# A change to a kernel

A Trainium2 kernel in raw Bass. Each change is traced through the code before it is run; then its result is given, and at the end why.

## The inputs

From the reference program:

~~~python
kernel_name = 'mk_gnn_ffn_d1_gnn_r8_d37eb0'
~~~

The reference program's inputs, by name, type and shape:

~~~text
x: float32 [6250, 256]
src: int32 [100000]
dst: int32 [100000]
L0_gnn_W1: float32 [512, 256]
L0_gnn_g1: float32 [512]
L0_gnn_b1: float32 [512]
L0_gnn_W2: float32 [256, 512]
L0_gnn_g2: float32 [256]
L0_gnn_b2: float32 [256]
L0_ffn_W1: float32 [256, 1024]
L0_ffn_b1: float32 [1024]
L0_ffn_Wg: float32 [1024, 8]
L0_ffn_bg: float32 [8]
L0_ffn_Wd: float32 [8, 1024, 256]
L0_ffn_bd: float32 [8, 256]
~~~

## The kernel

This version passes the check below. Parts that the changes do not touch are left out, as marked.

~~~python
from contextlib import ExitStack
import concourse.bass as bass
from concourse import mybir
F32, F16, I32, F32R = mybir.dt.float32, mybir.dt.float16, mybir.dt.int32, mybir.dt.float32r
ACT = mybir.ActivationFunctionType
ALU = mybir.AluOpType
AX = mybir.AxisListType
P = 128
N, C, IC, HID, NEXP, NE = 6250, 256, 512, 1024, 8, 100000
EPS = 1e-5
NT = -(-N // P)
NP_ = NT * P
LAST = N - (NT - 1) * P
KC, KI, KH = C // P, IC // P, HID // P
WIN = 5
NW = N // WIN
# ... lines 17 to 23 stand in the diff
WP = ND * P // HALF
WB = P // HALF * WJ
GPB = WB // 2
OHR = 6
TPG = 18
SLOTS = TPG * P
BT = 6
NBAT = NG * TPG // BT
GR = 6
GOR = 4
XT = 16
ITEMS = NT + -(-NE // (XT * P))
NTE = -(-NE // P)
ROW = 8
NROWS = 12512
EPAD = 800 * P
PADROW = NE // ROW
FAR = 1 << 20
T1SCALE = 2048.0
def gnn_ffn_kernel(nc, x, src, dst, w1t, g1, b1, w2t, g2, b2, fw1, fb1, fwg, fbg, fwd, fbd, out, upto=99):
    with ExitStack() as ctx:
        m = Names()
        m.sem = lambda name: ctx.enter_context(nc.semaphore(name))
        early = ctx.enter_context(ExitStack())
        m.early = []
        def short_sem(name):
            m.early.append(early.enter_context(nc.semaphore(name)))
            return m.early[-1]
        m.short_sem = short_sem
        base = 16512
        def at(name, off, shape, dt):
            return nc.alloc_sbuf_tensor_at(name, shape, dt, offset=base + off)
        R1, R2, R3, R4, R5 = 0, 52224, 102400, 152576, 177664
        END = 229368 - base
        m.at = at
        m.r1, m.r2, m.r3, m.r4, m.r5 = R1, R2, R3, R4, R5
        m.x = at("x_sb", R3, [P, NT, C], F32)
        m.table1 = at("table1", R1, [P, NT, 2 * C], F16)
        m.table2 = at("table2", R2, [P, NT, 2 * C], F16)
        m.agg1 = at("agg1", R2, [P, KC, NP_], F32)
        m.agg2 = at("agg2", R1, [P, KC, NP_], F32)
        m.adj = at("adj", R3, [P, 2, P, NT], F16)
        m.grows = at("grows", R3 + 25088, [P, GR, BT, 2 * C], F16)
        m.oh_g = at("oh_g", R3 + 61952, [P, GOR, BT, P], F16)
        m.tmp_d = at("tmp_d", R3 + 68096, [P, 2, C], F32)
        m.tmp_g = at("tmp_g", R3 + 70144, [P, 2, C], F32)
        m.xrows = at("xrows", R3 + 25088, [P, XT, 2 * C], F16)
        m.oh_x = at("oh_x", R3 + 61952, [P, XT, P], F16)
# ... lines 72 to 76 left out
        take = Place(m, R5)
# ... lines 78 to 80 left out
        m.gsrc = small("gsrc", [NG, TPG], I32)
        m.gloc = small("gloc", [NG, TPG], F32)
        m.id32 = small("id32", [P], F32)
        m.id16 = small("id16", [P], F16)
        m.iota_r = small("iota_r", [P], F16)
        m.iota_k = small("iota_k", [KEYS + 1], F16)
        m.ones = small("ones", [P], F32)
        m.disP = small("disP", [NT], F32)
        m.disA = small("disA", [NT], F32)
        m.dis2 = small("dis2", [NT], F32)
        m.mean = small("mean", [NT], F32)
        m.rstd = small("rstd", [NT], F32)
        m.levels = small("levels", [1], I32)
        m.bstart = small("bstart", [NT + 1], F32)
        m.bstart_i = small("bstart_i", [NT + 1], I32)
        m.row0 = small("row0", [WJ], F32)
        m.w5 = small("w5", [WJ], F32)
        m.bn_g1 = small("bn_g1", [KI], F32)
        m.bn_b1 = small("bn_b1", [KI], F32)
        m.bn_g2 = small("bn_g2", [KC], F32)
        m.bn_b2 = small("bn_b2", [KC], F32)
        m.aff_a1 = small("aff_a1", [KI], F32)
        m.aff_b1 = small("aff_b1", [KI], F32)
        m.scale2 = small("scale2", [1], F32)
        m.sc_col = small("sc_col", [8], F32)
        m.alpha = small("alpha", [KH], F32)
        m.beta = small("beta", [KH], F32)
        m.inv_g = small("inv_g", [1], F32)
        m.b1f = small("b1f", [KH], F32)
        m.reg_base = small("reg_base", [NEXP], F32)
        m.tile_row = small("tile_row", [64], I32)
        m.tile_exp = small("tile_exp", [64], I32)
        m.stats1 = small("stats1", [KI, NSB, 6], F32)
        m.stats2 = m.at("stats2", R5 + take.next - R5 - KI * NSB * 24, [P, KC, NT, 6], F32)
        m.work = take.next
        m.ps = ctx.enter_context(nc.psum_tensor("ps", [P, 8, 512], F32))
        m.src_pad = nc.dram_tensor("src_pad", [EPAD], I32, kind="Internal").ap()
        m.dst_pad = nc.dram_tensor("dst_pad", [EPAD], I32, kind="Internal").ap()
# ... lines 119 to 124 stand in the diff
        args = Names()
        args.x, args.src, args.dst, args.out = x, src, dst, out
        args.w1t, args.g1, args.b1, args.w2t, args.g2, args.b2 = w1t, g1, b1, w2t, g2, b2
        args.fw1, args.fb1, args.fwg, args.fbg, args.fwd, args.fbd = fw1, fb1, fwg, fbg, fwd, fbd
        m.s_align = [m.sem(f"align_{n}") for n in ("dve", "rowi", "edges", "keyw", "keyt")]
        prepare(nc, m, args)
        if upto < 2: return m
        build_table1(nc, m, args)
        early.close()
        m.agg = aggregate_tensors(m)
        aggregate(nc, m, 0, m.table1, m.agg1, m.disA)
        if upto < 3: return m
        linear1(nc, m, args)
        if upto < 4: return m
        linear2(nc, m, args)
        aggregate(nc, m, 1, m.table2, m.agg2, m.disP)
        if upto < 5: return m
        m.gw = gate_weights(m)
        finish_gnn(nc, m, args)
        if upto < 6: return m
        ffn(nc, m, args)
        return m
class Names:
    pass
class Place:
    def __init__(self, m, start):
        self.m, self.next = m, start
    def __call__(self, name, shape, dt):
        size = mybir.dt.size(dt)
        for n in shape[1:]:
            size *= n
        t = self.m.at(name, self.next, shape, dt)
        self.next += -(-size // 32) * 32
        assert self.next <= self.m.end, (name, self.next - self.m.end)
        return t
# ... lines 160 to 202 left out
    t.keyw = m.at(f"keyw_{tag}", off + 2 * wide, [WP, WJ, P], F32)
    t.lowf = m.at(f"lowf_{tag}", off + 3 * wide, [WP, WJ, P], F32)
    t.rowi = m.at(f"rowi_{tag}", off + 4 * wide, [WP, WJ], I32)
    return t
def prepare(nc, m, a):
    NHALF = NTE // 2
    SG, SD = 7, 4
    assert NT % SG == 0
    scales = ffn_scales(m, a)
    off = m.r4
    head_i = m.at("head_i", off, [1, NTE], I32)
    head_f = m.at("head_f", off + 3136, [1, NTE], F32)
    heads = m.at("heads", off + 6272, [P, NTE], F32)
    junk = m.at("junk", off + 9408, [P, 2, NTE], F16)
    junk_a = m.at("junk_a", off + 12544, [P, 2, NTE], F16)
    near = m.at("near", 0, [P, NT, P], I32)
    less = m.at("less", m.r2, [P, NT, P], F16)
    take = Place(m, m.work)
    padt = m.at("padt", m.r1 + 25088, [1, 2, EPAD - NE], I32)
    far_f = take("far_f", [1, P], F32)
    nodes, tcnt, rowf = take("nodes", [P, NT], F32), take("tcnt", [P, NT], F32), take("nrowf", [P, NT], F32)
    rowi = take("nrowi", [P, NT], I32)
    cnt, first = take("cnt", [P, NT], F32), take("first", [P, NT], F32)
    firstT, nextT = take("firstT", [NT, P], F32), take("nextT", [NT, P], F32)
    degT = take("degT", [NT, P], F32)
    degP, nodesm = take("degP", [P, NT], F32), take("nodesm", [P, NT], F32)
    mhalfT = take("mhalfT", [P, P], F32)
    wa = take("win_a", [WP, WJ + 1], F32)
    gdst, gbase = take("gdst", [P, NG, TPG], I32), take("gbase", [P, NG], F32)
    bcnt = take("bcnt", [1, NT], F32)
    wi, wi8 = take("win_i", [WP, WJ], I32), take("win_i8", [WP, WJ], I32)
    wn, wm = take("win_n", [WP, WJ], F32), take("win_m", [WP, 1], F32)
    lv = take("lv", [1, 8], F32)
    st, mv, vare = take("ln_st", [P, NT, 6], F32), take("ln_mv", [P, NT, 2], F32), take("vare", [P, NT], F32)
# ... lines 237 to 243 stand in the diff
    s_wm, s_wmT, s_vare, s_rstd, s_par, s_xtail = S("a_wm"), S("a_wmT"), S("a_vare"), S("a_rstd"), S("a_par"), S("a_xtail")
    with nc.Block() as block:
        @block.sync
        def _(sp):
            with nc.allow_non_contiguous_dma("the first dst of each edge tile"):
                sp.dma_start(head_i[0:1, :], bass.AP(a.dst.tensor, 0, [[P, 1], [P, NTE]])).then_inc(s_heads, 16)
            sp.dma_start(m.dst_pad[0:NE], a.dst).then_inc(s_copy, 16)
            sp.dma_start(m.src_pad[0:NE], a.src).then_inc(s_copy, 16)
            sp.wait_ge(s_pad_mem, 1)
            sp.dma_start(m.src_pad[NE:EPAD].rearrange("(a n) -> a n", a=1), padt[0:1, 0, :]).then_inc(s_pads, 16)
            sp.dma_start(m.dst_pad[NE:EPAD].rearrange("(a n) -> a n", a=1), padt[0:1, 1, :]).then_inc(s_pads, 16)
            sp.dma_start(m.first_dram[NP_:NP_ + P].rearrange("(a n) -> a n", a=1), far_f[0:1, :]).then_inc(s_pads, 16)
            for i in range(6):
                sp.dma_start(m.x[:, 8 * i:8 * i + 8, :],
                             a.x[1024 * i:1024 * (i + 1), :].rearrange("(t p) c -> p t c", p=P)).then_inc(s_x, 16)
            sp.wait_ge(s_xtail, 1)
            sp.dma_start(m.x[:LAST, NT - 1, :], a.x[(NT - 1) * P:N, :]).then_inc(s_x, 16)
            sp.wait_ge(s_copy, 32)
            sp.wait_ge(s_pads, 48)
            for k, pad in enumerate((m.src_pad, m.dst_pad)):
                sp.dma_start(m.edge_rows[:, k * P:(k + 1) * P],
                             bass.AP(pad.tensor, 0, [[ROW, NROWS], [1, P]])).then_inc(s_rows, 16)
            with nc.allow_non_contiguous_dma("batch norm's parameters to partitions"):
                sp.dma_start(m.bn_g1[:, :], a.g1.rearrange("(f p) -> p f", p=P)).then_inc(s_par, 16)
                sp.dma_start(m.bn_b1[:, :], a.b1.rearrange("(f p) -> p f", p=P)).then_inc(s_par, 16)
                sp.dma_start(m.bn_g2[:, :], a.g2.rearrange("(f p) -> p f", p=P)).then_inc(s_par, 16)
                sp.dma_start(m.bn_b2[:, :], a.b2.rearrange("(f p) -> p f", p=P)).then_inc(s_par, 16)
            scales[0](nc, sp)
            sp.wait_ge(s_firstS, 1)
            sp.dma_start(m.first_dram[0:NP_].rearrange("(t p) -> t p", p=P), firstT[:, :]).then_inc(s_fd, 16)
            sp.wait_ge(s_fd, 16)
            sp.dma_start(nextT[:, :], m.first_dram[1:NP_ + 1].rearrange("(t p) -> t p", p=P)).then_inc(s_next, 16)
            with nc.allow_non_contiguous_dma("the first edge of each window and of each block"):
                sp.dma_start(wa[:, :], bass.AP(m.first_dram.tensor, 0, [[HALF, WP], [WIN, WJ + 1]])).then_inc(s_next, 16)
                sp.dma_start(m.bstart[:, :], bass.AP(m.first_dram.tensor, 0, [[0, P], [P, NT + 1]])).then_inc(s_next, 16)
            sp.wait_ge(s_bs, 1)
            for g in range(NG):
                at = sp.value_load(m.bstart_i[0:1, ND + g:ND + g + 1], min_val=0, max_val=NE)
# ... lines 282 to 284 left out
            sp.wait_ge(s_gidx, 32 * NG)
        @block.scalar
        def _(act):
# ... lines 288 to 298 left out
            act.wait_ge(s_near, 16 * NT)
            scales[1](act)
        @block.gpsimd
        def _(pool):
            pool.iota(nodes[:, :], [[P, NT]], base=0, channel_multiplier=1, allow_small_or_imprecise_dtypes=True).then_inc(s_const, 1)
            pool.memset(m.id32[:, :], 0.0).then_inc(s_const, 1)
            pool.memset(m.id16[:, :], 0.0).then_inc(s_const, 1)
            pool.memset(mhalfT[:, :], -0.5).then_inc(s_const, 1)
            pool.wait_ge(s_const, 4)
            for mat in (m.id32, m.id16):
                pool.affine_select(out=mat[:, :], in_=mat[:, :], compare_op=ALU.not_equal, fill=1.0,
                                   base=0, pattern=[[-1, P]], channel_multiplier=1).then_inc(s_const, 1)
            pool.iota(m.iota_r[:, :], [[1, P]], base=0, channel_multiplier=0, allow_small_or_imprecise_dtypes=True).then_inc(s_const, 1)
            pool.iota(m.iota_k[:, :], [[1, KEYS + 1]], base=0, channel_multiplier=0, allow_small_or_imprecise_dtypes=True).then_inc(s_const, 1)
            pool.iota(m.w5[:WP, :], [[WIN, WJ]], base=0, channel_multiplier=HALF, allow_small_or_imprecise_dtypes=True).then_inc(s_const, 1)
            pool.iota(gbase[:, :], [[P, NG]], base=ND * P, channel_multiplier=0, allow_small_or_imprecise_dtypes=True).then_inc(s_const, 1)
            pool.wait_ge(s_copy, 32)
            pool.wait_ge(s_pads, 48)
            for i in range(NT):
                if i % SG == 0:
                    pool.wait_ge(s_nrow, i // SG + 1)
                pool.indirect_dma_start(near[:, i, :], None, m.dst_pad.rearrange("(t p) -> t p", p=P),
                                        bass.IndirectOffsetOnAxis(ap=rowi[:, i:i + 1], axis=0)).then_inc(s_near, 16)
# ... lines 322 to 328 left out
        def _(pe):
            pe.wait_ge(s_headf, 2)
            for k in range(2):
                pe.matmul(m.ps[:, k, 0:NHALF], m.ones[0:1, :], head_f[0:1, k * NHALF:(k + 1) * NHALF],
                          start=True, stop=True).then_inc(s_headp, 1)
            pe.wait_ge(s_const, 6)
            pe.wait_ge(s_first, 1)
            pe.transpose(m.ps[:NT, 2, 0:P], first[:, :], m.id32[:, :]).then_inc(s_firstT, 1)
# ... lines 337 to 343 left out
        def _(dve):
            link = chain_on(m, dve)
            dve.memset(m.ones[:, :], 1.0).then_inc(s_headf, 1)
# ... lines 347 to 351 left out
            dve.tensor_copy(head_f[:, :], head_i[:, :]).then_inc(s_headf, 1)
            dve.wait_ge(s_headp, 2)
            link(dve.tensor_copy(heads[:, :].rearrange("p (k n) -> p k n", k=2), m.ps[:, 0:2, 0:NHALF]))
            dve.wait_ge(s_const, 1)
            dve.tensor_scalar(nodesm[:, :], nodes[:, :], -0.5, None, ALU.add).then_inc(s_heads_b, 1)
            for q in range(NT // SG):
# ... lines 358 to 370 left out
                dve.tensor_copy(rowi[:, g], rowf[:, g]).then_inc(s_nrow, 1)
# ... lines 372 to 380 left out
            dve.wait_ge(s_near, 16 * NT)
            link(dve.tensor_tensor(less[:, :, :], near[:, :, :], nodes[:, :].unsqueeze(2).to_broadcast([P, NT, P]), ALU.is_lt))
            link(dve.tensor_reduce(cnt[:, :], less[:, :, :], AX.X, ALU.add))
            dve.scalar_tensor_tensor(first[:, :], rowf[:, :], float(P), cnt[:, :], ALU.mult, ALU.add).then_inc(s_first, 1)
            dve.wait_ge(s_firstT, 1)
# ... lines 386 to 397 left out
            def levels(dve):
# ... lines 399 to 401 left out
                link(dve.tensor_reduce(lv[:, 1:2], bcnt[:, ND:NT], AX.X, ALU.max))
# ... lines 403 to 407 left out
            def meanwhile(dve):
                levels(dve)
                scales[3](dve)
                dve.wait_ge(s_gidx, 32 * NG)
                link(dve.tensor_tensor(m.gloc[:, :, :], gdst[:, :, :], gbase[:, :].unsqueeze(2).to_broadcast([P, NG, TPG]), ALU.subtract))
            dve.wait_ge(s_rstd, 1)
            dve.wait_ge(s_const, 10)
# ... lines 415 to 417 left out
def build_table1(nc, m, a):
    scale, shift = m.at("t1_scale", m.work, [P, NT], F32), m.at("t1_shift", m.work + 224, [P, NT], F32)
    s_scale, s_xs, s_hi, s_lo = m.sem("b_scale"), m.sem("b_xs"), m.sem("b_hi"), m.sem("b_lo")
    groups = table_groups()
    last = len(groups) - 1
    ours = [g for g in range(last) if g % 4 == 3]
    s_xd, s_out = m.sem("b_xd"), m.sem("b_out")
    with nc.Block() as block:
        @block.gpsimd
        def _(pool):
            for sem in m.early:
                pool.sem_clear(sem)
# ... lines 430 to 445 left out
                    for i in range(t2, t2 + k2):
                        ins = dve.tensor_scalar(m.x[:, i, :], m.x[:, i, :], m.mean[:, i:i + 1], scale[:, i:i + 1], ALU.subtract, ALU.mult)
                    ins.then_inc(s_xd, 1)
                    dve.wait_ge(s_xd, ours.index(g + 2) + 1)
                dve.wait_ge(s_hi, g + 1)
                dve.tensor_tensor(m.table1[:, t0:t0 + k, C:], m.x[:, t0:t0 + k, :], m.table1[:, t0:t0 + k, :C],
                                  ALU.subtract).then_inc(s_lo, 1)
        @block.scalar
        def _(act):
            def normalise(g):
                t0, k = groups[g]
                for i in range(t0, t0 + k):
                    ins = act.activation(m.x[:, i, :], m.x[:, i, :], ACT.Identity, bias=shift[:, i:i + 1], scale=scale[:, i:i + 1])
                ins.then_inc(s_xs, 1)
            act.wait_ge(s_scale, 1)
            normalise(0)
            for g, (t0, k) in enumerate(groups):
                if g < last and g + 1 not in ours:
                    normalise(g + 1)
                if g in ours:
                    act.wait_ge(s_xd, ours.index(g) + 1)
                else:
                    act.wait_ge(s_xs, g + 1 - sum(o < g for o in ours))
                act.activation(m.table1[:, t0:t0 + k, :C], m.x[:, t0:t0 + k, :], ACT.Copy).then_inc(s_hi, 1)
def store_table(sp, m, table, t0, t1, s_out):
    sp.dma_start(m.table_dram[t0 * P:t1 * P, :].rearrange("(t p) c -> p t c", p=P), table[:, t0:t1, :]).then_inc(s_out, 16)
def batches(i):
    return range(NBAT * i // ND, NBAT * (i + 1) // ND) if 0 <= i < ND else range(0)
def finished(i):
    return [n // (TPG // BT) for n in batches(i) if n % (TPG // BT) == TPG // BT - 1]
def window(w):
    half, j = divmod(w, WJ)
    return half, j, min(WIN, HALF - WIN * j)
def aggregate_tensors(m):
# ... lines 480 to 485 stand in the diff
    a.dis, a.item = take("x_dis", [P, 1], F32), take("x_item", [P, 1], F32)
    a.blk, a.prev, a.own = take("x_blk", [P, 1], F32), take("x_prev", [P, 1], F32), take("x_own", [P, 1], F32)
    a.at, a.at_i, a.blk_i = take("x_at", [P, 1], F32), take("x_at_i", [1, 1], I32), take("x_blk_i", [1, 1], I32)
    a.cnt, a.cnt_i, a.end = take("x_cnt", [P, NT], F32), take("x_cnt_i", [P, NT], I32), take("x_end", [P, 2, NT], F32)
    a.first, a.sel, a.pick = take("x_first", [P, NT], F32), take("x_sel", [P, NT], F32), take("x_pick", [P, NT], F32)
    a.tmp = m.tmp_d
    S = m.sem
# ... lines 493 to 498 stand in the diff
    a.x_oh, a.x_mm, a.x_tmp, a.x_tp, a.x_end = S("agg_x_oh"), S("agg_x_mm"), S("agg_x_tmp"), S("agg_x_tp"), S("agg_x_end")
    a.s_stats, a.x_init, a.x_seen = S("agg_stats"), S("agg_x_init"), S("agg_x_seen")
    return a
# ... lines 502 to 508 stand in the diff
        return ND + g
    def again(eng, before, each, after=None):
        nlev = eng.value_load(m.levels[0:1, 0:1], min_val=1, max_val=2)
        with eng.If(nlev > 1):
            before()
            with eng.Fori(0, ITEMS) as n:
                each(eng.snap(n + second * ITEMS))
            if after:
                after()
    def stats(dve, b):
        n = P if b < NT - 1 else LAST
        for h in range(KC):
            last = dve.bn_stats(m.stats2[:, h, b, :], agg[:, h, b * P:b * P + n])
# ... lines 522 to 529 stand in the diff
            dve.tensor_scalar(a.oh_r[:, n % OHR, i, :], m.iota_r[:, :], m.keyrem[:, 1, j, p:p + 1], None, ALU.is_equal)
            last = dve.tensor_scalar(a.oh_k[:, n % OHR, i, :], m.iota_k[:, :], m.keyrem[:, 0, j, p:p + 1], None, ALU.is_equal)
        last.then_inc(a.s_oh, 1)
    def gather_one_hots(dve, n):
        if bat0 + n >= GOR:
            dve.wait_ge(a.s_gused, bat0 + n - GOR + 1)
        g, part = divmod(n, PT)
        for j in range(BT):
            last = dve.tensor_scalar(m.oh_g[:, n % GOR, j, :], m.iota_r[:, :],
                                     m.gloc[:, g, part * BT + j:part * BT + j + 1], None, ALU.is_equal)
        last.then_inc(a.s_goh, 1)
    def v_dense_out(dve, b):
        dve.wait_ge(a.s_dhi, blk0 + b + 1)
        dve.scalar_tensor_tensor(m.tmp_d[:, b % 2, :], m.ps[:, 3 + b % 2, 0:C], dis[:, b:b + 1], m.tmp_d[:, b % 2, :],
                                 ALU.mult, ALU.add).then_inc(a.s_dev, 1)
    def v_gather_out(dve, g):
        b = block_of(g)
        dve.wait_ge(a.s_ghi, gb0 + g + 1)
        dve.scalar_tensor_tensor(m.tmp_g[:, g % 2, :], m.ps[:, 5 + g % 2, 0:C], dis[:, b:b + 1], m.tmp_g[:, g % 2, :],
                                 ALU.mult, ALU.add).then_inc(a.s_gev, 1)
    def v_main(dve):
# ... lines 551 to 557 stand in the diff
                if g == 6 and 0 <= k - 2 < ND:
                    v_dense_out(dve, k - 2)
                if g == 8:
                    for q in finished(k - 2):
                        v_gather_out(dve, q)
                if second and g == 11:
                    if 0 <= k - 3:
                        dve.wait_ge(a.s_dout, blk0 + k - 2)
                        stats(dve, k - 3)
                    for q in finished(k - 3):
                        dve.wait_ge(a.s_gout, gb0 + q + 1)
                        stats(dve, block_of(q))
        if second:
            dve.wait_ge(a.s_dout, blk0 + ND)
            stats(dve, ND - 1)
            for q in finished(ND - 1):
                dve.wait_ge(a.s_gout, gb0 + q + 1)
                stats(dve, block_of(q))
    def v_again(dve):
        def before():
            def link(ins):
                ins.then_inc(a.x_init, 1)
                before.n += 1
                dve.wait_ge(a.x_init, before.n)
            before.n = 18 * second
            dve.wait_ge(a.s_dout, blk0 + ND)
            dve.wait_ge(a.s_gout, gb0 + NG)
            if second:
                dve.wait_ge(a.s_stats, NT)
            link(dve.memset(agg[:, :, :], 0.0))
            link(dve.memset(a.item[:, :], 0.0))
            link(dve.memset(a.prev[:, :], -1.0))
            link(dve.tensor_tensor(a.cnt[:, :], m.bstart[:, 1:NT + 1], m.bstart[:, 0:NT], ALU.subtract))
            link(dve.tensor_scalar(a.cnt[:, :], a.cnt[:, :], float(XT * P - 1), float(XT * P), ALU.add, ALU.max))
# ... lines 592 to 595 left out
            for k in range(6):
# ... lines 597 to 599 left out
                dve.wait_ge(a.x_end, 6 * second + k + 1)
# ... lines 601 to 607 left out
            link(dve.tensor_scalar(a.sel[:, :], a.end[:, 0, :], a.item[:, 0:1], None, ALU.is_le, ALU.add, accum_out=a.blk[:, :]), 1)
            link(dve.tensor_scalar(a.blk[:, :], a.blk[:, :], float(NT - 1), None, ALU.min), 2)
            link(dve.tensor_tensor(a.own[:, :], a.blk[:, :], a.prev[:, :], ALU.not_equal), 3)
            link(dve.tensor_scalar(a.sel[:, :], m.iota_k[:, 0:NT], a.blk[:, 0:1], None, ALU.is_equal), 4)
            link(dve.tensor_tensor(a.pick[:, :], a.sel[:, :], a.first[:, :], ALU.mult), 5)
            link(dve.tensor_reduce(a.at[:, :], a.pick[:, :], AX.X, ALU.add), 6)
            link(dve.scalar_tensor_tensor(a.at[:, :], a.item[:, :], float(XT * P), a.at[:, :], ALU.mult, ALU.add), 7)
            link(dve.tensor_scalar(a.at[:, :], a.at[:, :], float(NE), None, ALU.min), 8)
            link(dve.tensor_tensor(a.pick[:, :], a.sel[:, :], dis[:, :], ALU.mult), 9)
            link(dve.tensor_reduce(a.dis[:, :], a.pick[:, :], AX.X, ALU.add), 10)
            link(dve.tensor_scalar(a.idl[:, :], m.id16[:, :], a.own[:, 0:1], None, ALU.mult), 11)
            link(dve.tensor_copy(a.prev[:, :], a.blk[:, :]), 12)
            link(dve.tensor_scalar(a.item[:, :], a.item[:, :], 1.0, None, ALU.add), 13)
            link(dve.tensor_scalar(a.base[:, :], a.blk[:, :], float(P), None, ALU.mult), 14)
            link(dve.tensor_copy(a.blk_i[:, :], a.blk[0:1, :]), 15)
            link(dve.tensor_copy(a.at_i[:, :], a.at[0:1, :]), 16)
            dve.sem_inc(a.x_at, 1)
            b = dve.value_load(a.blk_i[0:1, 0:1], min_val=0, max_val=NT - 1)
            dve.wait_ge(a.x_idx, it * 32 + 32)
            link(dve.tensor_scalar(a.loc[:, :], a.dst[:, :], a.base[:, 0:1], None, ALU.subtract), 17)
            for j in range(XT):
                last = dve.tensor_scalar(m.oh_x[:, j, :], m.iota_r[:, :], a.loc[:, j:j + 1], None, ALU.is_equal)
            last.then_inc(a.x_oh, 1)
            dve.wait_ge(a.x_mm, it + 1)
            link(dve.tensor_scalar(a.tmp[:, 0, :], m.ps[:, 3, C:2 * C], a.dis[:, 0:1], None, ALU.mult), 18)
            link(dve.scalar_tensor_tensor(a.tmp[:, 0, :], m.ps[:, 3, 0:C], a.dis[:, 0:1], a.tmp[:, 0, :], ALU.mult, ALU.add), 19)
            dve.sem_inc(a.x_tmp, 1)
            dve.wait_ge(a.x_tp, it + 1)
            for h in range(KC):
                cols = bass.ds(b * P, P)
                link(dve.tensor_tensor(agg[:, h, cols], agg[:, h, cols], m.ps[:, 7, h * P:(h + 1) * P], ALU.add), 20 + h)
        def after():
            for b in range(NT):
                stats(dve, b)
# ... lines 642 to 650 stand in the diff
            last = pe.matmul(m.ps[:, n % 3, at:at + keys], a.oh_r[:, n % OHR, i, :], a.oh_k[:, n % OHR, i, 0:keys],
                             start=True, stop=True)
            at += keys
        last.then_inc(a.s_build, 1)
    def gather_batch(pe, n):
        g, part = divmod(n, PT)
        acc = m.ps[:, 5 + g % 2, :]
        if part == 0:
            if gb0 + g >= 2:
                pe.wait_ge(a.s_gev, gb0 + g - 1)
            pe.matmul(acc, m.id16[:, :], table[:, block_of(g), :], start=True, stop=False)
        pe.wait_ge(a.s_gat[n % GR], 16 * BT * (second * uses[n % GR] + n // GR + 1))
        pe.wait_ge(a.s_goh, bat0 + n + 1)
        for j in range(BT):
            last = pe.matmul(acc, m.oh_g[:, n % GOR, j, :], m.grows[:, n % GR, j, :],
                             start=False, stop=part == PT - 1 and j == BT - 1)
        last.then_inc(a.s_gused, 1)
    def turn_dense(pe, b):
        pe.wait_ge(a.s_dev, blk0 + b + 1)
        done = gb0 + sum(len(finished(i)) for i in range(b))
        if done:
            pe.wait_ge(a.s_gout, done)
        if blk0 + b >= 1:
            pe.wait_ge(a.s_dout, blk0 + b)
        for h in range(KC):
            last = pe.transpose(m.ps[:, 7, h * P:(h + 1) * P], m.tmp_d[:, b % 2, h * P:(h + 1) * P], m.id32[:, :])
        last.then_inc(a.s_dtp, 1)
    def turn_gather(pe, g, i):
        pe.wait_ge(a.s_gev, gb0 + g + 1)
        pe.wait_ge(a.s_dout, blk0 + i)
        for h in range(KC):
# ... lines 682 to 699 stand in the diff
                if c == 20:
                    for g in finished(i - 1):
                        turn_gather(pe, g, i)
# ... lines 703 to 709 stand in the diff
        def each(it):
            pe.wait_ge(a.x_at, it + 1)
            pe.sem_inc(a.x_seen, 1)
            b = pe.value_load(a.blk_i[0:1, 0:1], min_val=0, max_val=NT - 1)
            pe.wait_ge(a.x_oh, it + 1)
            pe.wait_ge(a.x_gat, it * (16 * XT) + 16 * XT)
            pe.matmul(m.ps[:, 3, :], a.idl[:, :], table[:, bass.ds(b, 1), :].rearrange("p a c -> p (a c)"), start=True, stop=False)
            for j in range(XT):
                last = pe.matmul(m.ps[:, 3, :], m.oh_x[:, j, :], m.xrows[:, j, :], start=False, stop=j == XT - 1)
            last.then_inc(a.x_mm, 1)
            pe.wait_ge(a.x_tmp, it + 1)
            for h in range(KC):
                last = pe.transpose(m.ps[:, 7, h * P:(h + 1) * P], a.tmp[:, 0, h * P:(h + 1) * P], m.id32[:, :])
            last.then_inc(a.x_tp, 1)
# ... lines 724 to 730 stand in the diff
                       ACT.Copy).then_inc(a.s_adj, 1)
    def a_dense_lo(act, b):
        act.wait_ge(a.s_dense, blk0 + b + 1)
        act.activation(m.tmp_d[:, b % 2, :], m.ps[:, 3 + b % 2, C:2 * C], ACT.Copy, scale=dis[:, b:b + 1]).then_inc(a.s_dhi, 1)
    def a_gather_lo(act, g):
        b = block_of(g)
        act.wait_ge(a.s_gused, bat0 + PT * (g + 1))
        act.activation(m.tmp_g[:, g % 2, :], m.ps[:, 5 + g % 2, C:2 * C], ACT.Copy, scale=dis[:, b:b + 1]).then_inc(a.s_ghi, 1)
    def a_out(act, b, at, s_tp, n, s_out):
        act.wait_ge(s_tp, n)
        act.activation(agg[:, :, b * P:(b + 1) * P], m.ps[:, 7, at:at + C].rearrange("p (h d) -> p h d", h=KC),
                       ACT.Copy).then_inc(s_out, 1)
    def a_main(act):
        for k in range(ND + 2):
            for g in range(GPB):
                if g == 0 and 0 <= k - 2 < ND:
                    a_dense_lo(act, k - 2)
# ... lines 748 to 754 stand in the diff
                if g == 7:
                    for q in finished(k - 2):
                        a_out(act, block_of(q), C, a.s_gtp, gb0 + q + 1, a.s_gout)
    def p_main(pool):
        for n in range(NBAT):
            g, part = divmod(n, PT)
            if bat0 + n >= GR:
                pool.wait_ge(a.s_gused, bat0 + n - GR + 1)
            for j in range(BT):
                pool.indirect_dma_start(m.grows[:, n % GR, j, :], None, m.table_dram,
                                        bass.IndirectOffsetOnAxis(ap=m.gsrc[:, g, part * BT + j:part * BT + j + 1], axis=0)
                                        ).then_inc(a.s_gat[n % GR], 16)
    def p_again(pool):
        def each(it):
            pool.wait_ge(a.x_idx, it * 32 + 32)
            pool.sem_inc(a.x_seen, 1)
            for j in range(XT):
# ... lines 772 to 777 stand in the diff
            sp.sem_inc(a.x_seen, 1)
            at = sp.value_load(a.at_i[0:1, 0:1], min_val=0, max_val=NE)
            for to, pad in ((a.src, m.src_pad), (a.dst, m.dst_pad)):
                sp.dma_start(to[:, :], pad[bass.ds(at, XT * P)].rearrange("(p j) -> p j", j=XT)).then_inc(a.x_idx, 16)
        again(sp, lambda: None, each)
    with nc.Block() as block:
        @block.vector
        def _(dve):
            v_main(dve)
            v_again(dve)
        @block.tensor
        def _(pe):
            t_main(pe)
            t_again(pe)
        @block.scalar
        def _(act):
            a_main(act)
        @block.gpsimd
        def _(pool):
            p_main(pool)
# ... lines 798 to 803 stand in the diff
        act.wait_ge(s_in, n_in)
        act.activation(hi, raw, ACT.Copy).then_inc(s_hi, 1)
    if dve is not None:
        dve.wait_ge(s_hi, n_hi)
        dve.tensor_tensor(lo, raw, hi.bitcast(F32), ALU.subtract).then_inc(s_lo, 1)
def linear1(nc, m, a):
    take = Place(m, m.work)
    w_hi, w_lo = take("w1_hi", [P, KC, IC], F32R), take("w1_lo", [P, KC, IC], F32R)
    raw = m.at("w1_raw", m.r3, [P, KC, IC], F32)
    u_hi, u_lo = take("u_hi", [P, 2, KC, SB], F32R), take("u_lo", [P, 2, KC, SB], F32R)
    S = m.sem
    s_raw, s_whi, s_wlo = S("d_raw"), S("d_whi"), S("d_wlo")
    s_uhi, s_ulo = S("d_uhi"), S("d_ulo")
    s_mm = S("d_mm")
    s_h = S("d_h")
    h_of = (m.h01, m.h23)
    cols = lambda s: bass.ds(s * SB, SB)
    with nc.Block() as block:
        @block.sync
        def _(sp):
            sp.dma_start(raw[:, :, :], a.w1t.rearrange("(k p) f -> p k f", p=P)).then_inc(s_raw, 16)
        def walk(eng, step):
            for n in range(3):
                step(n, n % 2, n)
            with eng.Fori(1, (NSB - 3) // 2) as k:
                step(2 * k + 1, 1, None)
                step(2 * k + 2, 0, None)
            for n in range(NSB - 2, NSB):
                step(n, n % 2, n)
        @block.vector
        def _(dve):
            for h in h_of:
                dve.memset(h[:, :, N:NP_], 0.0)
            f32r_halves(dve, None, raw[:, :, :], w_hi[:, :, :], w_lo[:, :, :], None, 0, s_whi, 1, s_wlo)
# ... lines 838 to 893 left out
def norm1(nc, m, a):
    take = Place(m, m.work)
# ... lines 896 to 898 left out
    take = Place(m, m.r3 - 2048)
# ... lines 900 to 903 left out
    S = m.sem
# ... lines 905 to 958 left out
def linear2(nc, m, a):
    norm1(nc, m, a)
    take = Place(m, m.work2)
    h_hi, h_lo = take("h_hi", [P, 2, KI, P], F32R), take("h_lo", [P, 2, KI, P], F32R)
    S = m.sem
# ... lines 964 to 1046 left out
def finish_gnn(nc, m, a):
    x = m.x
    x1 = m.at("x1_sb", m.r2, [P, NT, C], F32)
    take = Place(m, m.work)
# ... lines 1051 to 1055 left out
    RX, NG = 4, 7
# ... lines 1057 to 1059 left out
    S = m.sem
# ... lines 1061 to 1064 left out
    with nc.Block() as block:
# ... lines 1066 to 1082 left out
        def _(pool):
# ... lines 1084 to 1087 left out
            for q in range(NT // NG):
                t = slice(q * NG, (q + 1) * NG)
# ... lines 1090 to 1092 left out
        def _(dve):
# ... lines 1094 to 1116 left out
            def stats(g):
                t0, k = pairs[g]
                dve.wait_ge(s_x1, g + 1)
                for i in range(t0, t0 + k):
                    dve.bn_stats(st3[:, i, :], x1[:, i, :]).then_inc(s_sum, 1)
                    if (i + 1) % NG == 0:
                        t = slice(i + 1 - NG, i + 1)
                        dve.wait_ge(s_sum, i + 1)
                        for n in range(i + 1 - NG, i + 1):
# ... lines 1126 to 1128 left out
                        if NG < i + 1 <= NG * (ACTQ + 1):
                            shifts((i + 1) // NG - 2)
            def shifts(q):
                t = slice(q * NG, (q + 1) * NG)
# ... lines 1133 to 1142 left out
            dve.wait_ge(s_rs3, NT // NG)
            for i in range(ACTQ * NG, NT):
                dve.tensor_scalar(m.rows[:, i, 0:C], x1[:, i, :], mv3[:, i, 0:1], rs3[:, i:i + 1], ALU.subtract, ALU.mult)
        @block.scalar
        def _(act):
            def normalise(q):
                act.wait_ge(s_shift3, q + 1)
                for i in range(q * NG, (q + 1) * NG):
# ... lines 1151 to 1181 left out
def ffn_scales(m, a):
    raw = m.at("w1f_abs", m.r1 + NP_ * 4, [P, KC, HID], F32)
    wd_raw = m.at("wd_abs", m.r1 + NP_ * 4 + 8192, [P, 2, NEXP, C], F32)
    take = Place(m, m.r1 + NP_ * 4 + 8192 * 3)
# ... lines 1186 to 1189 left out
    S = m.sem
# ... lines 1191 to 1249 left out
def ffn(nc, m, a):
    take = Place(m, m.r2)
    m.wd_hi, m.wd_lo = take("wd_hi", [P, NEXP, KH, C], F16), take("wd_lo", [P, NEXP, KH, C], F16)
# ... lines 1253 to 1255 left out
    m.h_hi, m.h_lo = take("h16_hi", [P, 2, KH, 2 * P], F16), take("h16_lo", [P, 2, KH, 2 * P], F16)
# ... lines 1257 to 1263 left out
def hidden_semaphores(m, tag):
    u = Names()
    u.first = 0
    u.tr = m.sem(f"{tag}_tr")
    u.xthi = m.sem(f"{tag}_xthi")
    u.xt = m.sem(f"{tag}_xt")
    u.up = m.sem(f"{tag}_up")
    u.gelu = m.sem(f"{tag}_gelu")
    u.hi = m.sem(f"{tag}_hi")
    u.own = m.sem(f"{tag}_own")
    u.split = m.sem(f"{tag}_split")
    u.done = m.sem(f"{tag}_done")
# ... lines 1276 to 1354 left out
def gate_weights(m):
# ... lines 1356 to 1360 left out
    g.s_w1, g.s_par, g.s_wd0 = m.sem("i_w1"), m.sem("i_par"), m.sem("i_wd0")
    return g
def gate(nc, m, a):
# ... lines 1364 to 1366 left out
    wd_raw = (m.gw.wd_raw0, m.at("wd_raw1", m.work, [P, NEXP, C], F32))
    assert m.work3 <= m.r5 - 8192 - 512
    take = Place(m, m.work + 8192)
    wg = take("wg", [P, KH, 2 * NEXP], F16)
    tri, ones16 = take("tri", [P, P], F16), take("ones16", [P, P], F16)
# ... lines 1372 to 1375 left out
    oh, ohf = take("oh", [P, 2, 2, NEXP], F16), take("ohf", [P, 2, 2, NEXP], F32)
# ... lines 1377 to 1384 left out
    S = m.sem
    (s_w1hi, s_w1lo, s_wdhi, s_wdfree, s_const, s_oh, s_rk, s_slot, s_scat,
# ... lines 1387 to 1401 left out
    with nc.Block() as block:
# ... lines 1403 to 1413 left out
        def _(pool):
            pool.iota(rows[:, :, RW - 1].bitcast(I32), [[P, NT]], base=0, channel_multiplier=1).then_inc(s_const, 1)
# ... lines 1416 to 1419 left out
            pool.affine_select(out=tri[:, :], in_=tri[:, :], compare_op=ALU.is_ge, fill=0.0,
                               base=-1, pattern=[[1, P]], channel_multiplier=-1).then_inc(s_const, 1)
            pool.affine_select(out=valid[:, :], in_=valid[:, :], compare_op=ALU.is_ge, fill=0.0,
                               base=LAST - 1, pattern=[[0, 1]], channel_multiplier=-1).then_inc(s_const, 1)
            pool.iota(prow[:, RW - 1:RW].bitcast(I32), [[0, 1]], base=N, channel_multiplier=0).then_inc(s_const, 1)
            pool.iota(prio[:, :], [[-1, NEXP]], base=NEXP, channel_multiplier=0, allow_small_or_imprecise_dtypes=True).then_inc(s_const, 1)
            for t in (run, m.reg_base):
                pool.iota(t[:, :], [[REG, NEXP]], base=0, channel_multiplier=0, allow_small_or_imprecise_dtypes=True).then_inc(s_const, 1)
            pool.iota(padf[:, :], [[REG, NEXP + 1]], base=0, channel_multiplier=1, allow_small_or_imprecise_dtypes=True).then_inc(s_const, 1)
            pool.iota(pcol[:, :], [[0, 1]], base=0, channel_multiplier=1, allow_small_or_imprecise_dtypes=True).then_inc(s_const, 1)
            pool.iota(tv[:, :], [[1, 64]], base=0, channel_multiplier=0, allow_small_or_imprecise_dtypes=True).then_inc(s_const, 1)
            pool.wait_ge(s_const, 10)
# ... lines 1432 to 1450 left out
        def _(pe):
            pe_ahead(pe, u)
            pe.wait_ge(s_w1lo, 1)
            pe.wait_ge(s_const, 10)
# ... lines 1455 to 1463 left out
            def ranks(pe, i, par, ntile, n):
                pe.wait_ge(s_oh, i + 1)
# ... lines 1466 to 1493 left out
        def _(act):
# ... lines 1495 to 1508 left out
            act.wait_ge(s_oh, NPAIR + 1)
            act.activation(lg[:, 0:NT, :], lg[:, 0:NT, :], ACT.Exp).then_inc(s_ex, 1)
        @block.vector
        def _(dve):
# ... lines 1513 to 1523 left out
            dve.wait_ge(s_const, 10)
            def choose(dve, i, par, ntile):
# ... lines 1526 to 1543 left out
                dve.tensor_copy(oh[:, par, t, :], ohf[:, par, t, :]).then_inc(s_oh, 1)
# ... lines 1545 to 1600 left out
def experts(nc, m, a):
    RB4 = 4
    take = Place(m, m.r1)
# ... lines 1604 to 1610 left out
    S = m.sem
# ... lines 1612 to 1727 left out
def kernel(**inputs):
# ... lines 1729 to 1733 left out
    aps = [nc.dram_tensor(name, v.shape, mybir.dt.from_np(v.dtype), kind="ExternalInput").ap()
           for name, v in arrays.items()]
    out = nc.dram_tensor("out", (N, C), F32, kind="ExternalOutput").ap()
# ... lines 1737 to 1740 left out
~~~

## The check

Each version is built for the chip and then run in the instruction-level simulator with its race detector on. The run must end, and the outputs must be finite and agree with the reference within bounds. A version can fail by a data race, a semaphore race, a deadlock, NaN or inf, wrong values, a read of memory that it has not written, or a refusal by the build. The simulator fills memory that was never written with NaN and refuses most reads of bytes that still belong to an earlier tile.

## Change 1, to the kernel above

~~~diff
--- before.py
+++ after.py
@@ -17,7 +17,7 @@
 SB = 250
 NSB = N // SB
 KEYS = WIN * NT
-ND = 28
+ND = 30
 NG = NT - ND
 HALF = 64
 WJ = -(-HALF // WIN)
@@ -119,6 +119,7 @@
         m.edge_rows = nc.dram_tensor("edge_rows", [NROWS, 2 * P], I32, kind="Internal").ap()
         m.first_dram = nc.dram_tensor("first_dram", [(NT + 1) * P], F32, kind="Internal").ap()
         m.table_dram = nc.dram_tensor("table_dram", [NP_, 2 * C], F16, kind="Internal").ap()
+        m.adj_dram = nc.dram_tensor("adj_dram", [ND, P, P, NT], F16, kind="Internal").ap()
         m.sorted_rows = nc.dram_tensor("sorted_rows", [(NEXP + 1) * REG, RW], F32, kind="Internal").ap()
         m.x1_dram = nc.dram_tensor("x1_dram", [NP_, C + 1], F32, kind="Internal").ap()
         m.s_chain, m.chained = m.sem("chain"), 0
@@ -237,7 +238,7 @@
     t = align_tensors(m, "pa")
     S = m.short_sem
     s_x, s_heads, s_pads, s_pad_mem, s_copy, s_rows = S("a_x"), S("a_heads"), S("a_pads"), S("a_pad_mem"), S("a_copy"), S("a_rows")
-    s_const, s_headf, s_headp, s_nrow, s_near, s_first, s_firstT = S("a_const"), S("a_headf"), S("a_headp"), S("a_nrow"), S("a_near"), S("a_first"), S("a_firstT")
+    s_const, s_headf, s_headp, s_nrow, s_near, s_first, s_firstT = S("a_const"), S("a_headf"), S("a_headp"), S("a_nrow"), m.sem("a_near"), S("a_first"), S("a_firstT")
     s_firstS, s_fd, s_next, s_deg, s_dis = S("a_firstS"), S("a_fd"), S("a_next"), S("a_deg"), S("a_dis")
     s_degP, s_bs, s_gidx = S("a_degP"), S("a_bs"), S("a_gidx")
     s_heads_b, s_sign, s_signs = S("a_heads_b"), S("a_sign"), S("a_signs")
@@ -480,6 +481,8 @@
     a = Names()
     take = Place(m, m.work)
     a.oh_r, a.oh_k = take("oh_r", [P, OHR, 2, P], F16), take("oh_k", [P, OHR, 2, KEYS + 1], F16)
+    take = Place(m, m.work)
+    a.again = (m.adj[:, 0, :, :], m.adj[:, 1, :, :], take("adj_c", [P, P, NT], F16)[:, :, :])
     a.idl = take("x_idl", [P, P], F16)
     a.src, a.dst = take("x_src", [P, XT], I32), take("x_dst", [P, XT], I32)
     a.loc, a.base = take("x_loc", [P, XT], F32), take("x_base", [P, 1], F32)
@@ -493,6 +496,7 @@
     a.s_oh, a.s_build, a.s_adj = S("agg_oh"), S("agg_build"), S("agg_adj")
     a.s_dense, a.s_dhi, a.s_dev, a.s_dtp, a.s_dout = S("agg_dense"), S("agg_dhi"), S("agg_dev"), S("agg_dtp"), S("agg_dout")
     a.s_gat = [S(f"agg_gat{q}") for q in range(GR)]
+    a.s_kept, a.s_back = [S("agg_kept0"), S("agg_kept1")], [S(f"agg_back{q}") for q in range(3)]
     a.s_goh, a.s_gused = S("agg_goh"), S("agg_gused")
     a.s_ghi, a.s_gev, a.s_gtp, a.s_gout = S("agg_ghi"), S("agg_gev"), S("agg_gtp"), S("agg_gout")
     a.x_chain, a.x_at, a.x_idx, a.x_gat = S("agg_x_chain"), S("agg_x_at"), S("agg_x_idx"), S("agg_x_gat")
@@ -502,7 +506,7 @@
 def aggregate(nc, m, second, table, agg, dis):
     a = m.agg
     PT = TPG // BT
-    oh0, blk0, bat0, gb0 = second * ND * GPB, second * ND, second * NBAT, second * NG
+    blk0, bat0, gb0 = second * ND, second * NBAT, second * NG
     uses = [len(range(q, NBAT, GR)) for q in range(GR)]
     CHAIN = 21
     def block_of(g):
@@ -522,8 +526,8 @@
         last.then_inc(a.s_stats, 1)
     def one_hots(dve, k, g):
         n = k * GPB + g
-        if oh0 + n >= OHR:
-            dve.wait_ge(a.s_build, oh0 + n - OHR + 1)
+        if n >= OHR:
+            dve.wait_ge(a.s_build, n - OHR + 1)
         for i in range(2):
             half, j, _ = window(2 * g + i)
             p = 2 * k + half
@@ -551,7 +555,7 @@
         for k in range(ND + 2):
             mine = batches(k - 1)
             for g in range(GPB):
-                if k < ND:
+                if k < ND and not second:
                     one_hots(dve, k, g)
                 if g in (0, 4, 9) and (0, 4, 9).index(g) < len(mine):
                     gather_one_hots(dve, mine[(0, 4, 9).index(g)])
@@ -642,9 +646,9 @@
         again(dve, before, each, after if second else None)
     def build_group(pe, k, g):
         n = k * GPB + g
-        pe.wait_ge(a.s_oh, oh0 + n + 1)
-        if oh0 + n >= 3:
-            pe.wait_ge(a.s_adj, oh0 + n - 2)
+        pe.wait_ge(a.s_oh, n + 1)
+        if n >= 3:
+            pe.wait_ge(a.s_adj, n - 2)
         at = 0
         for i in range(2):
             keys = window(2 * g + i)[2] * NT
@@ -682,18 +686,24 @@
             last = pe.transpose(m.ps[:, 7, C + h * P:C + (h + 1) * P], m.tmp_g[:, g % 2, h * P:(h + 1) * P], m.id32[:, :])
         last.then_inc(a.s_gtp, 1)
     def t_main(pe):
-        for g in range(GPB):
-            build_group(pe, 0, g)
+        if not second:
+            for g in range(GPB):
+                build_group(pe, 0, g)
         for i in range(ND + 1):
             if i < ND:
                 acc = m.ps[:, 3 + i % 2, :]
                 if blk0 + i >= 2:
                     pe.wait_ge(a.s_dev, blk0 + i - 1)
                 pe.matmul(acc, m.id16[:, :], table[:, i, :], start=True, stop=False)
-                pe.wait_ge(a.s_adj, oh0 + (i + 1) * GPB)
+                if second:
+                    pe.wait_ge(a.s_back[i % 3], 16 * (i // 3 + 1))
+                    adj = a.again[i % 3]
+                else:
+                    pe.wait_ge(a.s_adj, (i + 1) * GPB)
+                    adj = m.adj[:, i % 2, :, :]
             mine = batches(i)
             for c in range(NT):
-                if i + 1 < ND and c % 3 == 0 and c // 3 < GPB:
+                if not second and i + 1 < ND and c % 3 == 0 and c // 3 < GPB:
                     build_group(pe, i + 1, c // 3)
                 if c == 12 and i >= 1:
                     turn_dense(pe, i - 1)
@@ -703,7 +713,7 @@
                 if c in (6, 22, 38) and (6, 22, 38).index(c) < len(mine):
                     gather_batch(pe, mine[(6, 22, 38).index(c)])
                 if i < ND:
-                    last = pe.matmul(acc, m.adj[:, i % 2, :, c], table[:, c, :], start=False, stop=c == NT - 1)
+                    last = pe.matmul(acc, adj[:, :, c], table[:, c, :], start=False, stop=c == NT - 1)
             if i < ND:
                 last.then_inc(a.s_dense, 1)
     def t_again(pe):
@@ -724,7 +734,9 @@
         again(pe, lambda: None, each)
     def a_build(act, k, g):
         n = k * GPB + g
-        act.wait_ge(a.s_build, oh0 + n + 1)
+        if g == 0 and k >= 2:
+            act.wait_ge(a.s_kept[k % 2], 16 * (k // 2))
+        act.wait_ge(a.s_build, n + 1)
         half, j, first = window(2 * g)
         d0, wide = half * HALF + WIN * j, first + window(2 * g + 1)[2]
         act.activation(m.adj[:, k % 2, d0:d0 + wide, :].rearrange("r d c -> r (d c)"), m.ps[:, n % 3, 0:wide * NT],
@@ -748,7 +760,7 @@
                 if g == 2:
                     for q in finished(k - 2):
                         a_gather_lo(act, q)
-                if k < ND:
+                if k < ND and not second:
                     a_build(act, k, g)
                 if g == 4 and 0 <= k - 2 < ND:
                     a_out(act, k - 2, 0, a.s_dtp, blk0 + k - 1, a.s_dout)
@@ -772,6 +784,18 @@
                 pool.indirect_dma_start(m.xrows[:, j, :], None, m.table_dram,
                                         bass.IndirectOffsetOnAxis(ap=a.src[:, j:j + 1], axis=0)).then_inc(a.x_gat, 16)
         again(pool, lambda: None, each)
+    def s_main(sp):
+        for k in range(ND):
+            if second:
+                if k >= 3:
+                    sp.wait_ge(a.s_dense, blk0 + k - 2)
+                sp.dma_start(a.again[k % 3], m.adj_dram[k, :, :, :]).then_inc(a.s_back[k % 3], 16)
+            else:
+                sp.wait_ge(a.s_adj, (k + 1) * GPB)
+                sp.dma_start(m.adj_dram[k, :, :, :], m.adj[:, k % 2, :, :]).then_inc(a.s_kept[k % 2], 16)
+        if not second:
+            for q in range(2):
+                sp.wait_ge(a.s_kept[q], 16 * len(range(q, ND, 2)))
     def s_again(sp):
         def each(it):
             sp.wait_ge(a.x_at, it + 1)
@@ -798,6 +822,7 @@
             p_again(pool)
         @block.sync
         def _(sp):
+            s_main(sp)
             s_again(sp)
 def f32r_halves(dve, act, raw, hi, lo, s_in, n_in, s_hi, n_hi, s_lo):
     if act is not None:
~~~

### Trace

1. Hunks in order.
   - `ND` 28→30, which moves `NG`, `WP`, `NBAT` and `batches`.
   - New DRAM tensor `adj_dram [30,128,128,49]` F16.
   - `a_near` moves from the short semaphores to `m.sem`.
   - `adj_c` is placed at `m.work` over `oh_r`/`oh_k`, and the `x_*` tensors move up.
   - New semaphores `s_kept[2]` and `s_back[3]`.
   - `oh0` goes. `one_hots`, `build_group` and `a_build` run only in the first pass.
   - `t_main` takes its adjacency from `a.again[i % 3]` in the second pass.
   - `a_build` gains a wait on `s_kept`.
   - New `s_main` on the sync queue stores adjacency in pass 0 and loads it in pass 1.

2. Constants. NT=49, so NG=19, WP=60, GPB=13 and NBAT=57. `batches(i)` is range(57i//30, 57(i+1)//30): i=0 gives {0}, i=1 gives {1,2}, i=29 gives {55,56}. No block has more than two batches, so the trigger lists (0,4,9) and (6,22,38) suffice. `block_of` gives 30..48, and groups end at batches 2, 5, ..., 56. The last one is in `finished(29)`, handled at k=31, which `range(ND + 2)` reaches.

3. Can the gather pipeline deadlock with the new rate? Group g starts at batch 3g and waits `s_gev >= gb0+g-1`, so group g-2 (last batch 3g-4) must be evacuated. Four batches at two per block are at least two blocks apart. DVE evacuates at k=i_f+2, slot 8. In pass 0 its `one_hots` there need builds of block i_f+2, which PE issues during i=i_f+1, before group g starts. No cycle.

4. Is every byte of a stored adjacency written? `a_build` covers `d0 = half*64+5*j` with `wide` columns. Group 0 covers 0..9, group 6 (windows 12 and 13) has d0=60 and wide=9, and group 12 ends at 127. All 128×49 elements are written. `s_main` waits `s_adj >= (k+1)*13`, exactly all groups of block k.

5. Can ACT overwrite a slot being stored? At k=2, g=0 it waits `s_kept[0] >= 16`, the store of block 0. The next increment on `s_kept[0]` is store 2, issued only after `s_adj >= 39`, which follows that wait. At k=29 it waits `s_kept[1] >= 16*14`; odd blocks 1..27 are 14 stores. The DMA page of the Trainium skill says that only the full 16 means landed, and that two DMAs in flight on one semaphore mislead; here each semaphore has one at a time. PE's reads of the slot are covered by `a_dense_lo(act, k - 2)`, which precedes `a_build(k,0)` and waits on `s_dense`.

6. Do the stores finish before pass 1? SP waits `s_kept[q] >= 16*15` for q=0 and 1 before leaving the block, and linear1 and linear2 have blocks of their own between. The DRAM bytes have a writer and a completion before the first load.

7. Loads. k=0,1,2 go to three distinct buffers and semaphores. k=3 waits `s_dense >= 30+1`, block 0's last matmul of this pass. PE passed `s_back[0] >= 16` before that matmul, so the second load on `s_back[0]` cannot confuse the first wait. At i=3 PE waits 32. At k=29 SP waits 30+27=57, meaning block 26 is done, and 26%3 = 29%3 = 2. At i=29 PE waits 16*10, and `range(2,30,3)` has 10 loads. The counts meet exactly, and every load is waited for.

8. Address overlap. `adj_c` takes 128*49*2=12544 bytes. `oh_r` takes 6*2*128*2=3072 and `oh_k` takes 6*2*246*2=5904, together 8976. In pass 0 only `oh_r`/`oh_k` use the range; in pass 1 only `adj_c`. `x_idl` begins at m.work+12544, clear of all. The `x_*` tensors are initialised in `before()` or rewritten per item. `adj` itself spans R3..R3+25088, ending where `grows` and `xrows` begin.

9. Does it fit? The x tensors are `x_idl` 256, three of `[P,XT]` 192, `cnt` and `cnt_i` 448, `end` 416, three more 672, and about nine 32-byte ones, near 2.3 KB. With 12544 that is under 15 KB. `linear1` takes 2*4096+2*4000=16192 from the same `m.work`, so this is not the tightest user. ND shrinks `gsrc` and `gloc` by 144 each; the declaration of `keyrem` is left out, so the net shift of `m.work` cannot be formed.

10. Which waits left with the builds in pass 1?
    - Banks 0..2 are unused then.
    - Bank 3+i%2: PE waits `s_dev`, and DVE reads only after ACT's `s_dhi`.
    - Banks 5 and 6: `s_gev` and `s_ghi` stand.
    - Bank 7: `turn_dense` waits for `s_gout` and `s_dout`, `turn_gather` waits for `s_dout`.
    - `tmp_d[b%2]` is rewritten by ACT only after `a_out(b-2)` waited on `s_dtp`; `tmp_g` likewise.
    - `oh_g` is held by `s_gused`.

    None leaned on `s_oh`, `s_build` or `s_adj`.

11. Pass 1 liveness. PE at i, c=12 waits `s_dev` for i-1, which DVE gives at k=i+1, slot 6. Before it DVE needs `s_gused` for batches four back and ACT's `a_dense_lo(i-1)`. Both need PE only through block i-1. `stats(k-3)` needs ACT's `a_out` from k-1. SP depends only on `s_dense`. No loop closes.

12. Operands. Sync-queue copies F16 to F16, SBUF↔DRAM, partition in dim 0, 12544 contiguous bytes per partition: legal without a cast. The stationary operand `adj[:, :, c]` has 128 columns at step 49, the same pattern as before.

13. `a_near` is no longer cleared by `for sem in m.early`. Is it used again? Its waits are all `16 * NT` in `prepare`, and its slot is never handed on, so no stale value reaches a new user. The others still get cleared in `build_table1`, a block before aggregation. Six more long-lived semaphores join the kernel's budget; the full list is not printed.

14. Preparation with WP=60. The `wa` read reaches element 59*64+65=3841, inside 6272. The transposes that fill `keyrem` are in omitted lines, so a bank split made for 56 columns cannot be excluded.

15. The riskiest new access is the DMA into `a.again[k % 3]`, closed by `sp.wait_ge(a.s_dense, blk0 + k - 2)`. The store side is closed by the `s_kept` wait in `a_build`. No fault shows in the printed lines; what remains is omitted ND-dependent preparation code and the space and semaphore totals. The forecast is a pass.

Verdict before the run: it passes the check (chance of passing: 77 in 100).

### Result

The version passed the check. It also gave the right result on a Trainium2 chip.

## Why change 1 passed

A near version failed with a semaphore race:

~~~text
SemaphoreRace: Pool (I-23091) drains, which waits for semaphore $129 j_gx1 to reach 1232, the software DGE's count for the DMAs it queued on it, but the semaphore is at 448 after being decremented or cleared without a dma_reset: on hardware Pool is still waiting (dma_reset the semaphore before clearing it).
~~~

From that version to this one:

~~~diff
--- before.py
+++ after.py
@@ -239,5 +239,5 @@
     S = m.short_sem
     s_x, s_heads, s_pads, s_pad_mem, s_copy, s_rows = S("a_x"), S("a_heads"), S("a_pads"), S("a_pad_mem"), S("a_copy"), S("a_rows")
-    s_const, s_headf, s_headp, s_nrow, s_near, s_first, s_firstT = S("a_const"), S("a_headf"), S("a_headp"), S("a_nrow"), S("a_near"), S("a_first"), S("a_firstT")
+    s_const, s_headf, s_headp, s_nrow, s_near, s_first, s_firstT = S("a_const"), S("a_headf"), S("a_headp"), S("a_nrow"), m.sem("a_near"), S("a_first"), S("a_firstT")
     s_firstS, s_fd, s_next, s_deg, s_dis = S("a_firstS"), S("a_fd"), S("a_next"), S("a_deg"), S("a_dis")
     s_degP, s_bs, s_gidx = S("a_degP"), S("a_bs"), S("a_gidx")
~~~

Pool counts what its software DGE queues on a semaphore, and that count survives a plain clear. `prepare` queues NT = 49 Pool gathers with `.then_inc(s_near, 16)`, 784 in all. In the near version `a_near` came from `S(...)`. So `pool.sem_clear(sem)` in `build_table1` zeroed it, and `early.close()` released its number for later semaphores.

The message fits exactly: Pool's drain expects 1232 on `$129 j_gx1`, the semaphore is at 448, and 1232 - 448 = 784 = 16 * 49. So `j_gx1` likely inherited `a_near`'s number with the stale count; the message names only `j_gx1`. That rule (`dma_reset the semaphore before clearing it`) comes from the message.

`m.sem("a_near")` keeps the semaphore out of `m.early`: it is neither cleared nor passed on, and value and count stay at 784 together.

The original kernel also had `S("a_near")` and passed. There the number was likely never handed on to a later semaphore. The five new semaphores `agg_kept0`, `agg_kept1` and `agg_back0` to `agg_back2` likely shifted the numbering (numbers not printed).

The new traffic is ordered by the `s_kept` wait in `a_build`, `sp.wait_ge(a.s_dense, blk0 + k - 2)` and the `s_back` wait before the matmuls.

The trace in hindsight. Steps 5 to 7 rightly closed the adjacency store and reload: 14 odd stores before block 29, 15 per parity at the end, 10 loads per buffer. Step 13 reached the decisive hunk and saw that the semaphore's "slot is never handed on", but its reason was a stale value for a new user. It missed Pool's own count of 784, which outlives `sem_clear`, so the protection was noticed without its cause. The result settles for this version the doubts left open on omitted lines: space and the offset of `m.work` in step 9, the semaphore total in step 13, and the preparation at `WP` = 60 in step 14.

To carry over. When a change adds semaphores to a kernel that clears and reuses their numbers, check whether any cleared one was incremented by Pool-issued DMAs: by the message it needs a dma_reset before the clear, and keeping it out of the cleared set avoided the fault here.
